# A change to a kernel

A Trainium2 kernel in raw Bass. Each change is traced through the code before it is run; then its result is given, and at the end why.

## The inputs

From the reference program:

~~~python
kernel_name = 'mk_decoder_preln_d4_seqx_r8_2d96be'
~~~

The reference program's inputs, by name, type and shape:

~~~text
x: float32 [4, 256, 256]
ctx_1024: float32 [4, 256, 128]
L0_attn_Wq: float32 [256, 256]
L0_attn_bq: float32 [256]
L0_attn_Wk: float32 [64, 256]
L0_attn_bk: float32 [64]
L0_attn_Wv: float32 [64, 256]
L0_attn_bv: float32 [64]
L0_attn_Wo: float32 [256, 256]
L0_attn_bo: float32 [256]
L0_xattn_in_proj_w: float32 [256, 128]
L0_xattn_conv_w: float32 [256, 1, 4]
L0_xattn_conv_b: float32 [256]
L0_xattn_x_proj_w: float32 [40, 256]
L0_xattn_dt_proj_w: float32 [256, 8]
L0_xattn_dt_proj_b: float32 [256]
L0_xattn_A_log: float32 [256, 16]
L0_xattn_D: float32 [256]
L0_ffn_ln1_w: float32 [256]
L0_ffn_wq: float32 [256, 2048]
L0_ffn_wk: float32 [256, 512]
L0_ffn_wv: float32 [256, 512]
L0_ffn_wo: float32 [2048, 256]
L0_ffn_ln2_w: float32 [256]
L0_ffn_gate_w: float32 [256, 8]
L0_ffn_w1: float32 [8, 256, 1024]
L0_ffn_w2: float32 [8, 1024, 256]
L0_ffn_w3: float32 [8, 256, 1024]
L1_attn_Wq: float32 [256, 256]
L1_attn_bq: float32 [256]
L1_attn_Wk: float32 [256, 256]
L1_attn_bk: float32 [256]
L1_attn_Wv: float32 [256, 256]
L1_attn_bv: float32 [256]
L1_attn_convq_w: float32 [256, 1, 3]
L1_attn_convq_b: float32 [256]
L1_attn_convk_w: float32 [256, 1, 3]
L1_attn_convk_b: float32 [256]
L1_attn_ssm_kernel: float32 [256, 256]
L1_attn_D_skip: float32 [256]
L1_attn_Wo: float32 [256, 256]
L1_attn_bo: float32 [256]
L1_xattn_in_proj_w: float32 [256, 128]
L1_xattn_conv_w: float32 [256, 4]
L1_xattn_conv_b: float32 [256]
L1_xattn_x_proj_w: float32 [40, 256]
L1_xattn_dt_proj_w: float32 [256, 8]
L1_xattn_dt_proj_b: float32 [256]
L1_xattn_A_log: float32 [256, 16]
L1_xattn_D: float32 [256]
L1_ffn_w_gating: float32 [2, 256, 1024]
L1_ffn_w_linear: float32 [1024, 256]
L2_attn_wq: float32 [512, 256]
L2_attn_wk: float32 [128, 256]
L2_attn_wv: float32 [64, 256]
L2_attn_wo: float32 [256, 256]
L2_attn_lambda_q1: float32 [8]
L2_attn_lambda_k1: float32 [8]
L2_attn_lambda_q2: float32 [8]
L2_attn_lambda_k2: float32 [8]
L2_xattn_Wq: float32 [256, 2048]
L2_xattn_Wk: float32 [128, 2048]
L2_xattn_Wv: float32 [128, 2048]
L2_xattn_Wo: float32 [2048, 256]
L2_xattn_gq: float32 [128]
L2_xattn_gk: float32 [128]
L2_ffn_ln1_w: float32 [256]
L2_ffn_ln2_w: float32 [256]
L2_ffn_kv_d_w: float32 [256, 64]
L2_ffn_q_d_w: float32 [256, 64]
L2_ffn_k_u_w: float32 [64, 128]
L2_ffn_v_u_w: float32 [64, 256]
L2_ffn_q_u_w: float32 [64, 128]
L2_ffn_rope_k_w: float32 [256, 128]
L2_ffn_rope_q_w: float32 [64, 128]
L2_ffn_o_w: float32 [256, 256]
L2_ffn_sh_gate: float32 [256, 128]
L2_ffn_sh_up: float32 [256, 128]
L2_ffn_sh_down: float32 [128, 256]
L2_ffn_r_gate: float32 [7, 256, 128]
L2_ffn_r_up: float32 [7, 256, 128]
L2_ffn_r_down: float32 [7, 128, 256]
L2_ffn_router_w: float32 [256, 7]
L2_ffn_router_b: float32 [7]
L3_attn_q_w: float32 [256, 256]
L3_attn_k_w: float32 [16, 256]
L3_attn_v_w: float32 [16, 256]
L3_attn_o_w: float32 [256, 256]
L3_xattn_Wq: float32 [128, 128]
L3_xattn_bq: float32 [128]
L3_xattn_Wk: float32 [128, 128]
L3_xattn_bk: float32 [128]
L3_ffn_gate_w: float32 [256, 768]
L3_ffn_up_w: float32 [256, 768]
L3_ffn_down_w: float32 [768, 256]
L3_ffn_gate_scale: float32 [768]
L3_ffn_up_scale: float32 [768]
L3_ffn_down_scale: float32 [256]
~~~

## The kernel

This version passes the check below. Parts that the changes do not touch are left out, as marked.

~~~python
import math
from contextlib import ExitStack
import numpy as np
import concourse.bass as bass
from concourse import mybir
F32 = mybir.dt.float32
F32R = mybir.dt.float32r
BF16 = mybir.dt.bfloat16
U32 = mybir.dt.uint32
U16 = mybir.dt.uint16
I32 = mybir.dt.int32
ALU = mybir.AluOpType
ACT = mybir.ActivationFunctionType
AX = mybir.AxisListType
P = 128
NB = 4
S = 256
D = 256
DC = 128
NT = NB * S // P
TOK = NB * S
# ... lines 22 to 65 left out
def pack_inputs(inp):
# ... lines 67 to 86 left out
    def spread(w):
# ... lines 88 to 90 left out
    out = {
# ... lines 92 to 94 left out
        "w_l0a": pk("l0a", dict(wqkv=kt(np.concatenate([spread(g[a + "Wq"]), g[a + "Wk"], g[a + "Wv"]]).T), wo=kt(spread(g[a + "Wo"].T)),
                                bqkv=first_row(np.concatenate([spread(g[a + "bq"]).ravel(), g[a + "bk"], g[a + "bv"]])), bo=first_row(g[a + "bo"]))),
# ... lines 97 to 104 left out
        "w_l2a": pk("l2a", dict(wq=kt(np.concatenate([spread(g[d + "wq"][:256]), spread(g[d + "wq"][256:])]).T),
                                wkv=kt(np.concatenate([g[d + "wk"], g[d + "wv"]]).T), wo=kt(spread(g[d + "wo"].T)),
# ... lines 107 to 139 left out
    def tick(self):
        self.sent += self.step
        return self.h, self.step
# ... lines 143 to 153 left out
        sb = self.buffers(ctx, "")
# ... lines 155 to 175 left out
    def sig(self, name, step=1):
        if name not in self.sigs:
            self.sigs[name] = Sig(self.nc, self.ctx, name, step)
        return self.sigs[name]
# ... lines 180 to 197 left out
        def sb(name, shape, dt=F32):
            return cx.enter_context(self.nc.sbuf_tensor(tag + name, shape, dt))
# ... lines 200 to 239 left out
class Norm:
    def __init__(self, k, cx, tag, dst, src):
        sb = k.buffers(cx, tag)
        self.k, self.dst, self.src = k, dst, src
        self.st, self.mv, self.r = sb("st", [P, NT, 6]), sb("mv", [P, NT, 2]), sb("r", [P, NT])
    def dve(self, rms, nth=1, half=False, collected=False):
# ... lines 246 to 270 left out
        for i in range(NT):
            if rms:
                dve.tensor_scalar(dst[:, i, :], src[:, i, :], r[:, i:i + 1], None, ALU.mult).then_inc(*xn.tick())
            else:
                dve.tensor_scalar(dst[:, i, :], src[:, i, :], mv[:, i, 0:1], r[:, i:i + 1],
                                  ALU.subtract, ALU.mult).then_inc(*xn.tick())
# ... lines 277 to 279 left out
class NormTwice:
    def __init__(self, k, cx, tag, xn, h, src):
        sb = k.buffers(cx, tag)
        self.k, self.xn, self.h, self.src = k, xn, h, src
        self.r, self.both = sb("r", [P, 2, NT]), sb("both", [P, NT])
    def dve(self):
# ... lines 286 to 299 left out
        for i in range(NT):
            dve.tensor_scalar(self.xn[:, i, :], self.src[:, i, :], k.mv[:, i, 0:1], self.both[:, i:i + 1],
                              ALU.subtract, ALU.mult).then_inc(*k.sig("normed").tick())
    def dve_first(self):
        k = self.k
        for i in range(NT):
            k.dve.tensor_scalar(self.h[:, i, :], self.src[:, i, :], k.mv[:, i, 0:1], self.r[:, 0, i:i + 1],
                                ALU.subtract, ALU.mult).then_inc(*k.sig("v").tick())
# ... lines 308 to 312 left out
class Turned:
    def __init__(self, k, dst, src, scale=None, busy=10, **cast):
        self.k, self.dst, self.src, self.scale, self.busy, self.cast = k, dst, src, scale, busy, cast
    def pe(self, ready):
        k, tp = self.k, self.k.sig("turned")
        k.warm(k.ps[:, 7, :], self.busy)
        for g, (c, t0) in enumerate(QUARTERS):
# ... lines 320 to 323 left out
    def act(self):
        k, tp, xa = self.k, self.k.sig("turned"), self.k.sig("turned_act")
        for g in (0, 3):
# ... lines 327 to 329 left out
            if self.scale is None:
                k.act.copy(out, k.ps[:, g, :], **self.cast).then_inc(*xa.tick())
# ... lines 332 to 360 left out
        last = k.pe.matmul(out, xT[:, c, t * P:(t + 1) * P], w[:, c, :], start=c == 0, stop=bias is None and c == n - 1)
    if bias is not None:
        last = k.pe.matmul(out, k.ones, bias, start=False, stop=True)
    last.then_inc(*k.sig("projected").tick())
def out_projection(k, tag, o, wo, acc, bias=None):
    with ExitStack() as cx:
        oT = k.buffers(cx, tag)("oT", [P, 2, TOK])
        turn = Turned(k, oT, o, busy=0)
# ... lines 369 to 374 left out
        def pe():
            for t in range(NT):
                turn.wait_tile(k.pe, t)
                project_pe(k, t, k.ps[:, (4 + t) % 8, 0:D], oT, wo, bias)
# ... lines 379 to 391 left out
class Scan:
    def __init__(self, k, cx, tag, wname):
        sb = k.buffers(cx, tag)
# ... lines 395 to 399 left out
        k, sb = self.k, self.k.buffers(cx, self.tag)
# ... lines 401 to 447 left out
    def act_step(self, n, bank):
        act, ac = self.k.act, self.chain
        if n in self.INNER:
            d, hf = divmod(n - self.INNER[0], 2)
            act.wait_ge(*self.in_ps(n - self.INNER[0] + 1))
            act.copy(self.xp[:, d, 2 * hf:2 * hf + 2, 3:3 + S], bank.rearrange("p (b s) -> p b s", s=S)).then_inc(*self.in_sb.tick())
# ... lines 454 to 457 left out
        if n in self.LOW:
            hf = n - self.LOW[0]
            act.wait_ge(*self.low_ps(hf + 1))
            act.copy(self.low[:, hf * HALF:(hf + 1) * HALF], bank[0:8, :]).then_inc(*self.low_sb.tick())
# ... lines 462 to 483 left out
    def dve_step(self, n, bank):
# ... lines 485 to 499 left out
        if n in self.ROWS:
# ... lines 501 to 507 left out
            dve.tensor_tensor(rest, bank[0:96, :], hb, ALU.subtract).then_inc(*self.bc_sb.tick())
# ... lines 509 to 513 left out
            dve.tensor_tensor(rest, rest, mb, ALU.subtract).then_inc(*v.tick())
# ... lines 515 to 542 left out
        k, sb = self.k, self.k.buffers(cx, self.tag)
# ... lines 544 to 606 left out
        sb = k.buffers(cx, tag)
# ... lines 608 to 646 left out
class Ssm:
    STEPS, RING, POOLED = 32, 3, range(5, 26)
    def __init__(self, k, cx, tag, wname):
        sb = k.buffers(cx, tag)
# ... lines 651 to 659 left out
        sb = self.k.buffers(cx, self.tag)
# ... lines 661 to 672 left out
    def act_inner(self, banks):
        k = self.k
        for d in range(2):
            for hf in range(2):
                k.act.wait_ge(*self.in_ps(2 * d + hf + 1))
                k.act.copy(self.xp[:, d, 2 * hf:2 * hf + 2, 3:3 + S], banks[2 * d + hf].rearrange("p (b s) -> p b s", s=S)).then_inc(*self.in_sb.tick())
# ... lines 679 to 709 left out
    def act_low(self, banks):
        for hf in range(2):
            self.k.act.wait_ge(*self.low_ps(hf + 1))
            self.k.act.copy(self.low[:, hf * HALF:(hf + 1) * HALF], banks[hf][0:40, :]).then_inc(*self.low_sb.tick())
# ... lines 714 to 760 left out
        k, sb = self.k, self.k.buffers(cx, self.tag)
# ... lines 762 to 860 left out
def small_attention(k, tag, hs, q, kk, vv, o, scan=None):
    pe, act, dve, pool, sp, ps = k.pe, k.act, k.dve, k.pool, k.sp, k.ps
    hd, R, PAR, NJ, KJ, KS, NB2, causal = hs.hd, hs.R, hs.PAR, hs.NJ, hs.KJ, hs.KS, hs.NB2, hs.causal
    H, K, NO, SPO, NU, NB_ = hs.H, 3 * hs.hd, len(hs.octets), len(hs.parts), len(hs.units), 3 if hs.causal else 2
# ... lines 865 to 871 left out
    cleared, hi_ok, lo_ok, dup_ok = k.sig("cleared"), k.sig("head_hi"), k.sig("head_lo"), k.sig("spread")
# ... lines 873 to 898 left out
    for kind in uses:
        for i, u in enumerate(uses[kind]):
            place[u] = kind, i
    SLOTS = 1 if scan else 2
    def ring(*u):
        kind, i = place[u]
        if kind == "others":
            return ps[:, 2:3, :]
        return ps[:, 2 * (i % SLOTS):2 * (i % SLOTS) + 2, :]
    def pair(*u):
        banks = ring(*u)
# ... lines 910 to 922 left out
    with ExitStack() as cx:
        sb = k.buffers(cx, tag)
# ... lines 925 to 928 left out
        PT, oT4, rinv = sb("probs", [P, 2, 2, 2, 4, S]), sb("oT4", [P, 2, 2, S]), sb("rinv", [P, 2, 2, 2, 4])
# ... lines 930 to 934 left out
        def at_pe():
            def turn(b, i):
                kind, x, m = turns[i]
                st = (sk if kind == "k" else sq)[:, :, :, :].bitcast(F32).rearrange("p t h r -> p t (h r)")
                banks = ring("turn", b, i)
# ... lines 940 to 947 left out
            def unit(b, u):
                z, (j, half) = b % 3, hs.units[u]
                banks = ring("unit", b, u)
# ... lines 951 to 965 left out
            def turn_rows(b):
                banks = ring("rows", b, 0)
# ... lines 968 to 1039 left out
        def at_act():
            def high(b, is_q):
# ... lines 1042 to 1045 left out
                act.copy(st[:, :, :, 0:hd], heads_of(src, b, n)).then_inc(*hi_ok.tick())
            def take_turned(b, i):
                kind, x, m = turns[i]
                dst, banks = (KT if kind == "k" else QT)[b % 3], ring("turn", b, i)
# ... lines 1050 to 1052 left out
                if m == 4:
                    act.copy(dst[:, x:x + 4, :].rearrange("p (a j) s -> p a (j s)", a=2), banks).then_inc(*t_sb.tick())
                else:
                    act.copy(dst[:, x:x + m, :].rearrange("p j s -> p (j s)"), banks[:, 0, 0:m * S]).then_inc(*t_sb.tick())
# ... lines 1057 to 1066 left out
            def copy_out(O):
# ... lines 1068 to 1070 left out
                act.copy(oT4[:, O % 2, :, :], pair("weigh", O, 0)).then_inc(*copied.tick())
# ... lines 1072 to 1088 left out
        def at_dve():
            def low(b, is_q):
                src, st, n, at = (q, sq, H, hd) if is_q else (kk, sk, KS, 2 * hd)
                dve.wait_ge(*hi_ok(2 * b + is_q + 1))
                dve.tensor_tensor(st[:, :, :, at:at + hd], heads_of(src, b, n), st[:, :, :, 0:hd].bitcast(F32), ALU.subtract).then_inc(*lo_ok.tick())
            def largest(b, u):
# ... lines 1095 to 1098 left out
                src = ring("unit", b, u)[:, :, 0:384] if causal else ring("unit", b, u)
# ... lines 1100 to 1103 left out
            def split_rows(b):
                src = ring("rows", b, 0)[0:H, 0, 0:S]
# ... lines 1106 to 1110 left out
                dve.scalar_tensor_tensor(mrow[:, 1, :], src, -1.0, mrow[:, 0, :].bitcast(F32), ALU.mult, ALU.subtract).then_inc(*max_taken.tick())
# ... lines 1112 to 1179 left out
def l0_attention(k, scan):
# ... lines 1181 to 1183 left out
    taken = k.sig("kv_taken")
    with ExitStack() as cx:
        sb = k.buffers(cx, "l0a_")
        qk, vv, o = sb("qk", [P, NT, 320]), sb("v", [P, NT, 8, 32]), sb("o", [P, NT, D])
        with ExitStack() as c2:
# ... lines 1189 to 1193 left out
            def at_pe():
# ... lines 1195 to 1202 left out
                pe.wait_ge(*taken(2))
                scan.pe_low(low)
                pe.wait_ge(*taken(6))
# ... lines 1206 to 1214 left out
            def rope(t):
# ... lines 1216 to 1226 left out
                dve.tensor_copy(vv[:, t, :, 0:8], src[:, 320:384].rearrange("p (h d) -> p h d", d=8)).then_inc(*taken.tick())
# ... lines 1228 to 1257 left out
def top2_weights(k, tag, pr, ne, cx):
    sb, dve, v = k.buffers(cx, tag), k.dve, k.sig("v")
# ... lines 1260 to 1263 left out
    src = pr
# ... lines 1265 to 1290 left out
    dve.tensor_tensor(pr[:, :, 0:ne], hot[0][:, :, 0:ne], hot[1][:, :, 0:ne], ALU.add).then_inc(*v.tick())
# ... lines 1292 to 1294 left out
        sb = k.buffers(cx, "l0f_")
# ... lines 1296 to 1299 left out
            def at_dve():
                norm.dve()
                turn.dve()
                norm.dve_first()
            k.act.wait_ge(*k.loaded("l0f"))
            k.dve.wait_ge(*k.loaded("l0f"))
            at_dve()
            norm.act()
            turn.act()
            turn.pe(k.sig("normed"))
            k.barrier()
        l0f_attention(k, h, xT, scan)
        with ExitStack() as c2:
            xn, slots = k.buffers(c2, "l0f_")("xn2", [P, NT, D]), Slots(k, c2)
            l0f_router(k, h, xT, xn, slots)
            l0f_experts(k, scan, h, xn, slots)
def l0f_attention(k, h, xT, scan):
    pe, act, dve, pool, sp, ps = k.pe, k.act, k.dve, k.pool, k.sp, k.ps
    hd, NG, N = 64, 8, 64
    w_hi, w_lo, x_hi, x_lo = k.sig("w_hi"), k.sig("w_lo"), k.sig("x_hi"), k.sig("x_lo")
    scale = 1.0 / math.sqrt(hd)
    slab_in, out_in = [k.sig("slab0", 16), k.sig("slab1", 16)], [k.sig("out0", 16), k.sig("out1", 16)]
# ... lines 1322 to 1327 stand in the diff
    def a_of(n):
        g, i = n // 8 + 1, n % 8
        return [(g, i)] if g < NG and (i in (0, 1, 3, 4) or g % 2 == 0) else []
    def nth(g, i):
        return 12 * (g // 2) + (8 + i + 1 - i // 3 if g % 2 else i + 1)
    def all_of(g):
        return nth(g, 4 if g % 2 else 7)
    def o_of(n):
        u = n - 6
        return [(u // 8, u % 8 // 2)] if u % 2 and 0 <= u < N else []
    STEPS = range(-8, N + 6)
    uses, place = [], {}
    for n in STEPS:
        uses += [("A", g, i) for g, i in a_of(n)] + scan.uses(n) + ([("V", n - 4, 0)] if 0 <= n - 4 < N else []) + [("O", g, i) for g, i in o_of(n)]
    for i, u in enumerate(uses):
        place[u] = i
    def ring(*u):
        return ps[:, 6 + place[u] % 2, :]
    def ring_free(*u):
        if place[u] < 2:
            return vc(0)
        kind, a, i = uses[place[u] - 2]
# ... lines 1350 to 1356 stand in the diff
            return v_sb(a + i - 5)
        return k_sb(a + i // 3 + 1) if i % 3 == 2 else q_sb(4 * a + i // 3 * 2 + i % 3 + 1)
    with ExitStack() as cx:
        sb = k.buffers(cx, "l0f_")
        slab, out_w = sb("slab", [P, 2, 1024]), sb("out_w", [P, 2, 512])
# ... lines 1362 to 1368 stand in the diff
            def project(g, i):
                bank = ring("A", g, i)
                if i == 0:
                    pe.wait_ge(*w_hi(g + 1))
                    pe.wait_ge(*w_lo(g + 1))
                if g == 0 and i % 3 == 0 and i < 6:
                    pe.wait_ge(*x_hi(i // 3 + 1))
                    pe.wait_ge(*x_lo(i // 3 + 1))
                pe.wait_ge(*ring_free("A", g, i))
                if i < 6:
                    hf, m2 = i // 3, i % 3
                    at, n = (512, P) if m2 == 2 else (0, D)
                    off, r = 0 if m2 == 2 else m2 * P, slice(hf * HALF, (hf + 1) * HALF)
                    terms = [(w, x, c) for c in range(2) for w, x in ((wh, xh), (wh, xl), (wl, xh))]
                    for j, (w, x, c) in enumerate(terms):
                        last = pe.matmul(bank, w[:, g % 2, at + c * n + off:at + c * n + off + P], x[:, c, r], start=j == 0, stop=j == 5)
                else:
                    w, t0 = slab[:, 0, 768:1024].rearrange("p (c n) -> p c n", c=2), 4 * (i - 6)
                    for t in range(4):
                        for c in range(2):
                            last = pe.matmul(bank[:, t * P:(t + 1) * P], xT[:, c, (t0 + t) * P:(t0 + t + 1) * P], w[:, c, :], start=c == 0, stop=c == 1)
                last.then_inc(*proj.tick())
            def score(u):
# ... lines 1392 to 1403 left out
                for i, (unit, mask) in enumerate(((k.identb, k.mask_qk), (k.ident_swap, k.mask_swap))):
# ... lines 1405 to 1407 left out
                last.then_inc(*scored.tick())
            def turn(u):
                pe.wait_ge(*normed(u + 1))
                if u:
                    pe.wait_ge(*t_act(u))
                    pe.wait_ge(*t_dve(u))
                for a in range(2):
                    for c in range(3):
                        last = pe.transpose(ps[:, 4 + a, c * P:(c + 1) * P], pr[:, u % 4, a, c * P:(c + 1) * P], k.ident)
                last.then_inc(*turned.tick())
            def weigh(u):
                g, b, p = split(u)
                bank = ring("V", u, 0)
                pe.wait_ge(*t_act(u + 1))
                pe.wait_ge(*t_dve(u + 1))
                pe.wait_ge(*v_sb(2 * (g // 2) + 2))
                pe.wait_ge(*ring_free("V", u, 0))
                for kt in range(2):
                    for a in range(2):
                        last = pe.matmul(bank[64 * a:64 * a + 64, kt * P:S], vt[:, g // 2 % 2, 2 * b + kt, a * hd:(a + 1) * hd], pT[:, u % 2, a, kt * S:kt * S + S - kt * P],
                                         start=kt == 0, stop=kt == 1, tile_position=(0, 64 * a))
                last.then_inc(*product.tick())
# ... lines 1430 to 1442 stand in the diff
                    score(n)
                for g, i in a_of(n):
                    project(g, i)
                for u in scan.uses(n):
                    scan.pe_step(n, ring(*u), ring_free(*u))
                if 0 <= n - 3 < N:
                    turn(n - 3)
                if 0 <= n - 4 < N:
                    weigh(n - 4)
                for g, i in o_of(n):
                    project_back(g, i)
        def at_act():
            def exponent(u):
                act.wait_ge(*peaked(u + 1))
                if u >= 4:
                    act.wait_ge(*turned(u - 3))
                for a in range(2):
                    for qt in range(2):
                        r = slice(0, P) if qt == 0 else slice(P, 384)
                        last = act.activation(pr[:, u % 4, a, r], ps[:, 2 * (u % 2) + a, r], ACT.Exp, scale=scale,
                                              bias=neg[:, u % 4, qt, a:a + 1], accum_out=tot[:, u % 4, qt, a:a + 1])
                last.then_inc(*weighed.tick())
            def take(g, i):
                act.wait_ge(*proj(nth(g, i)))
                bank = ring("A", g, i)
                if i < 6:
                    if i == 0 and g >= 2:
                        act.wait_ge(*scored(8 * (g - 1)))
                    act.copy(qT[:, g % 2, i % 3, i // 3 * HALF:(i // 3 + 1) * HALF], bank).then_inc(*q_sb.tick())
                else:
                    if g >= 4:
                        act.wait_ge(*product(8 * (g - 2)))
                    act.copy(vt[:, g // 2 % 2, 4 * (i - 6):4 * (i - 5), :].rearrange("p t d -> p (t d)"), bank).then_inc(*v_sb.tick())
            def take_turned(u):
                act.wait_ge(*turned(u + 1))
                if u >= 2:
                    act.wait_ge(*product(u - 1))
                act.copy(pT[:, u % 2, 0, :], ps[:, 4, 0:384]).then_inc(*t_act.tick())
# ... lines 1481 to 1489 stand in the diff
                    act.wait_ge(*proj(all_of(g - 2)))
                n = 512 if g % 2 else 768
                act.copy(wh[:, g % 2, 0:n], slab[:, g % 2, 0:n]).then_inc(*w_hi.tick())
# ... lines 1493 to 1500 stand in the diff
                    if i == 3 and g + 1 < NG:
                        high(g + 1)
                if scan.uses(n):
                    scan.act_step(n, ring("P", n, 0))
                if 0 <= n < N:
                    exponent(n)
                if not scan.uses(n):
                    scan.act_step(n, None)
                if 0 <= n - 3 < N:
                    take_turned(n - 3)
                if 0 <= n - 4 < N:
                    take_out(n - 4)
            k.root_table()
        def at_dve():
            def largest(u):
                dve.wait_ge(*scored(u + 1))
                if u >= 4:
                    dve.wait_ge(*weighed(u - 3))
                banks, m = ps[:, 2 * (u % 2):2 * (u % 2) + 2, :], neg[:, u % 4, :, :]
                dve.tensor_reduce(m[:, 0, :], banks[:, :, 0:P], AX.X, ALU.max).then_inc(*vc.tick())
                dve.tensor_reduce(m[:, 1, :], banks[:, :, P:P + S], AX.X, ALU.max).then_inc(*vc.tick())
                dve.wait_ge(*vc.now())
                dve.tensor_scalar(m, m, -scale, None, ALU.mult).then_inc(*peaked.tick())
            def take_k(g, i):
                dve.wait_ge(*proj(nth(g, i)))
                if g >= 4:
                    dve.wait_ge(*scored(8 * (g - 2)))
                dve.tensor_copy(kT[:, g // 2 % 2, i // 3 * HALF:(i // 3 + 1) * HALF], ring("A", g, i)).then_inc(*k_sb.tick())
            def invert(u):
                dve.wait_ge(*weighed(u + 1))
                dve.reciprocal(tot[:, u % 4, :, :], tot[:, u % 4, :, :]).then_inc(*inverse.tick())
            def take_turned(u):
                dve.wait_ge(*turned(u + 1))
# ... lines 1534 to 1539 stand in the diff
                if g:
                    dve.wait_ge(*added(4 * (g - 1) + i + 1))
                dve.tensor_tensor(hv, hv, ring("O", g, i), ALU.add).then_inc(*added.tick())
                if g == NG - 1:
                    k.statistics(h, [2 * i, 2 * i + 1], added(4 * g + i + 1))
                    if i == 3:
                        k.aggregate()
            for hf in range(2):
                r = slice(hf * HALF, (hf + 1) * HALF)
                dve.wait_ge(*x_hi(hf + 1))
                dve.tensor_tensor(xl[:, :, r], xT[:, :, r], xh[:, :, r].bitcast(F32), ALU.subtract).then_inc(*x_lo.tick())
            scan.dve_first()
            for n in STEPS:
                for g, i in a_of(n):
                    if i % 3 == 2 and i < 6:
                        take_k(g, i)
                if 0 <= n < N:
                    largest(n)
                if 0 <= n - 1 < N:
# ... lines 1559 to 1564 stand in the diff
        def at_pool():
            def low(g):
# ... lines 1567 to 1578 stand in the diff
                        r = slice(0, P) if qt == 0 else slice(P, 384)
                        last = pool.tensor_scalar(pr[:, u % 4, a, r], pr[:, u % 4, a, r], tot[:, u % 4, qt, a:a + 1], None, ALU.mult)
                last.then_inc(*normed.tick())
        def at_sp():
            def load_slab(g):
                if g >= 2:
                    sp.wait_ge(*proj(all_of(g - 2)))
                    sp.wait_ge(*w_lo(g - 1))
                n = 512 if g % 2 else 1024
                sp.dma_start(slab[:, g % 2, 0:n], k.dram["g_l0f"][g, :, 0:n]).then_inc(*slab_in[g % 2].tick())
            load_slab(0)
            for g in range(NG):
                if g + 1 < NG:
                    load_slab(g + 1)
                if g >= 2:
                    sp.wait_ge(*out_ps(4 * (g - 1)))
                sp.dma_start(out_w[:, g % 2, :], k.dram["g_l0f"][g, :, 1024:1536]).then_inc(*out_in[g % 2].tick())
            for s in (slab_in[0](4), slab_in[1](4), out_in[0](4), out_in[1](4)):
                sp.wait_ge(*s)
        at_pe()
        at_act()
        at_dve()
# ... lines 1601 to 1604 left out
class Slots:
    def __init__(self, k, cx):
        sb = k.buffers(cx, "l0f_")
# ... lines 1608 to 1610 left out
        self.before, self.again, self.limit, self.block = sb("before", [P, P]), sb("again", [P, 8, NT]), sb("limit", [P, 4]), sb("block", [P, NBLK])
# ... lines 1612 to 1632 left out
    def dve(self, pr):
# ... lines 1634 to 1642 left out
        src = pr
# ... lines 1644 to 1657 left out
        dve.tensor_tensor(s["exc"][:, :, :], s["inc"][:, :, :], s["cnt"][:, :, :], ALU.subtract).then_inc(*counted.tick())
# ... lines 1659 to 1667 left out
        step(dve.tensor_tensor(s["base"][:, :], s["end"][:, :], s["blocks"][:, :], ALU.subtract))
# ... lines 1669 to 1679 left out
def l0f_router(k, h, xT, xn, slots):
    w, v = k.w["l0f"], k.sig("v")
    pe, act, dve = k.pe, k.act, k.dve
    pj, taken, ex = k.sig("projected"), k.sig("q_taken"), k.sig("router_exp")
    with ExitStack() as cx:
        sb = k.buffers(cx, "l0f_")
        pr, mx = sb("pr", [P, NT, 8]), sb("mx", [P, NT])
# ... lines 1687 to 1695 left out
        def at_act():
            norm.act()
            turn.act()
            act.wait_ge(*taken(1))
            act.activation(pr[:, :, :], pr[:, :, :], ACT.Exp).then_inc(*ex.tick())
        def at_dve():
# ... lines 1702 to 1707 left out
            dve.tensor_tensor(pr[:, :, :], ps, bc(mx), ALU.subtract).then_inc(*taken.tick())
            dve.wait_ge(*ex(1))
            slots.dve(pr)
# ... lines 1711 to 1715 left out
def l0f_experts(k, scan, h, xn, slots):
# ... lines 1717 to 1721 left out
    spread, stored, fetched = k.sig("rows_spread", 16), [k.sig("blk0", 16), k.sig("blk1", 16)], [k.sig(f"fetched{t}", 16) for t in range(NT)]
    x_ps, x_hi, x_lo, w_hi, w_lo = k.sig("x_ps"), k.sig("x_hi"), k.sig("x_lo"), k.sig("w_hi"), k.sig("w_lo")
    up1, up3, relu, gated = k.sig("up1"), k.sig("up3"), k.sig("relu"), k.sig("gated")
    down, taken, added = k.sig("down"), k.sig("out_copied"), k.sig("added")
# ... lines 1726 to 1731 left out
    with ExitStack() as cx:
        sb = k.buffers(cx, "l0f_")
# ... lines 1734 to 1741 left out
        def at_pe():
# ... lines 1743 to 1750 left out
            def up(n):
# ... lines 1752 to 1755 left out
                for i, (at, ready, free) in enumerate(((0, up1, relu), (512, up3, gated))):
# ... lines 1757 to 1767 left out
            def downward(n):
# ... lines 1769 to 1771 left out
                if s == 0 and j >= 2:
                    pe.wait_ge(*taken(j - 1))
# ... lines 1774 to 1795 left out
        def at_act():
            def cut(n):
# ... lines 1798 to 1800 left out
                act.copy(wh[:, n % 3, :], raw[:, n % 4, :]).then_inc(*w_hi.tick())
# ... lines 1802 to 1807 left out
            def take_out(j):
# ... lines 1809 to 1811 left out
                act.copy(yb[:, j % 2, :, :].rearrange("p q d -> p (q d)"), ps[:, 4 + j % 2, :]).then_inc(*taken.tick())
# ... lines 1813 to 1831 left out
        def at_dve():
            def low_rows(j):
                dve.wait_ge(*x_hi(2 * j + 2))
                for c in range(2):
                    dve.scalar_tensor_tensor(xl[:, j % 2, c, :], ps[:, 6, c * BLOCK:(c + 1) * BLOCK], w["ln2"][:, c:c + 1],
                                             xh[:, j % 2, c, :].bitcast(F32), ALU.mult, ALU.subtract).then_inc(*x_lo.tick())
# ... lines 1838 to 1860 left out
        def at_pool():
            pool.wait_ge(*k.loaded("clear"))
            for r in range(2):
                for t in range(NT):
                    pool.indirect_dma_start(xs, bass.IndirectOffsetOnAxis(slots.slot[:, r, t:t + 1], 0), xn[:, t, :], None).then_inc(*spread.tick())
            for n in range(NS + 1):
                if n < NS:
# ... lines 1868 to 1870 left out
                    pool.tensor_tensor(wl[:, n % 3, :], raw[:, n % 4, :], wh[:, n % 3, :].bitcast(F32), ALU.subtract).then_inc(*w_lo.tick())
# ... lines 1872 to 1875 left out
        def at_sp():
# ... lines 1877 to 1888 left out
            def store(j):
                sp.wait_ge(*taken(j + 1))
                sp.dma_start(block_rows(ys, j), yb[:, j % 2, :, :]).then_inc(*stored[j % 2].tick())
            for n in range(NS + 3):
# ... lines 1893 to 1896 left out
                if n == 1:
                    sp.wait_ge(*spread(2 * NT))
# ... lines 1899 to 1914 left out
        prior = Prior(k, cx)
# ... lines 1916 to 1937 left out
class Prior:
    def __init__(self, k, cx):
        sb = k.buffers(cx, "prior_")
# ... lines 1941 to 1950 left out
    def pe(self):
        k, pe = self.k, self.k.pe
        pe.wait_ge(*k.loaded("l3x"))
        for z, n in enumerate(("wq", "wk")):
# ... lines 1955 to 1960 left out
        for g, (c, t0) in enumerate(QUARTERS):
# ... lines 1962 to 1965 left out
    def act(self):
# ... lines 1967 to 1977 left out
        for g, (c, t0) in enumerate(QUARTERS):
            act.wait_ge(*self.p_ps(g + 1))
            act.copy(self.aT[:, c, t0 * P:(t0 + 4) * P], k.ps[:, 4 + g, :]).then_inc(*self.turned.tick())
# ... lines 1981 to 1998 left out
class Quantise:
    def __init__(self, k, sb):
        self.k, self.M, self.I, self.limit = k, sb("M", [P, 3, HALF]), sb("I", [P, 3, HALF]), sb("limit", [P, 1])
# ... lines 2002 to 2006 left out
        act, I = self.k.act, self.I[:, slot, :]
# ... lines 2008 to 2011 left out
        act.activation(I, src, ACT.Square, scale=2.0 ** 50).then_inc(*self.sq.tick())
        act.wait_ge(*self.sq(2 * n + 1))
        act.activation(I, I, ACT.Relu, bias=self.limit[:, 0:1]).then_inc(*self.sq.tick())
# ... lines 2015 to 2027 left out
        dve, M, I, v = self.k.dve, self.M[:, slot, :], self.I[:, slot, :], self.k.sig("v")
# ... lines 2029 to 2043 left out
    def pool_out(self, dst, slot, n):
        self.k.pool.wait_ge(*self.round(n + 1))
        self.k.pool.tensor_tensor(dst, self.I[:, slot, :], self.M[:, slot, :], ALU.subtract).then_inc(*self.done.tick())
# ... lines 2047 to 2049 left out
        sb = k.buffers(cx, "l1f_early_")
# ... lines 2051 to 2077 left out
def l1_attention(k):
    w, v = k.w["l1a"], k.sig("v")
    pe, act, dve, pool, ps = k.pe, k.act, k.dve, k.pool, k.ps
    pj, taken, padded, conv = k.sig("projected"), k.sig("q_taken"), k.sig("cleared"), k.sig("conv")
    turned, kv_sb, f_ps, f_sb, kern_ps, kern_sb = k.sig("turned"), k.sig("kv_taken"), k.sig("freq_ps"), k.sig("freq_sb"), k.sig("kern_ps"), k.sig("kern_sb")
    pre, prod_d, prod_p, y_ps, y_ok = k.sig("pool_chain"), k.sig("prod_dve"), k.sig("prod_pool"), k.sig("y_ps"), k.sig("y_ready")
    with ExitStack() as cx:
        sb = k.buffers(cx, "l1a_")
# ... lines 2086 to 2091 left out
        with ExitStack() as c2:
# ... lines 2093 to 2098 left out
            def at_pe():
                turn.pe(k.sig("normed"))
                turn.wait_tile(pe, 7)
                for i, (n, dst, off, d, hf) in enumerate(JOBS):
                    if i >= 8:
                        pe.wait_ge(*taken(i - 7))
# ... lines 2105 to 2107 left out
                pe.wait_ge(*taken(5))
                k.warm(ps[:, 0, :], 60)
            def at_act():
# ... lines 2111 to 2113 left out
                for i, (n, dst, off, d, hf) in enumerate(JOBS):
                    act.wait_ge(*pj(i + 1))
                    act.activation(dst[:, d, 2 * hf:2 * hf + 2, off:off + S], ps[:, (4 + i) % 8, :].rearrange("p (b s) -> p b s", s=S),
                                   ACT.Identity, bias=w["b" + n][:, d:d + 1]).then_inc(*taken.tick())
                    if i % 2 == 1 and i // 2 + 1 < HERE:
                        early.act(i // 2 + 1)
            def at_dve():
# ... lines 2121 to 2125 left out
                for d in range(2):
                    dve.wait_ge(*taken(2 * d + 2))
# ... lines 2128 to 2134 left out
                    dve.wait_ge(*taken(4 + 2 * d + 2))
# ... lines 2136 to 2141 left out
                    dve.wait_ge(*taken(8 + 2 * d + 2))
# ... lines 2143 to 2151 left out
        with ExitStack() as c2:
# ... lines 2153 to 2161 left out
            def at_pe():
                for i, (lt, b0) in enumerate(TURNS):
# ... lines 2164 to 2174 left out
                for i, (cs, f, hf) in enumerate(FREQ):
# ... lines 2176 to 2185 left out
                for i, (d, b0) in enumerate(BACK):
                    for b in range(2):
                        for n, (cs, f) in enumerate([(cs, f) for cs in range(2) for f in range(2)]):
# ... lines 2189 to 2193 left out
            def at_act():
                for i, (lt, b0) in enumerate(TURNS):
                    act.wait_ge(*turned(i + 1))
                    act.copy(flat(kvT[:, lt, b0:b0 + 2, :]), ps[:, i, :]).then_inc(*kv_sb.tick())
                early.act(6)
                for i, (cs, f, hf) in enumerate(FREQ):
                    act.wait_ge(*f_ps(i + 1))
                    act.copy(flat(Xf[:, cs, f, 2 * hf:2 * hf + 2, :]), ps[:, (6 + i) % 8, :]).then_inc(*f_sb.tick())
# ... lines 2202 to 2208 left out
            def at_dve():
# ... lines 2210 to 2216 left out
                for f in range(2):
# ... lines 2218 to 2221 left out
                    dve.tensor_tensor(Y[:, 0, f], Y[:, 0, f], tm[:, 0], ALU.subtract).then_inc(*prod_d.tick())
# ... lines 2223 to 2225 left out
                for i, (d, b0) in enumerate(BACK):
# ... lines 2227 to 2261 left out
def l1_ffn(k):
# ... lines 2263 to 2267 left out
    with ExitStack() as cx:
        sb = k.buffers(cx, "l1f_")
# ... lines 2270 to 2290 left out
        N = 16
        def mine(n):
            return n % 2 == 1
        def at_pe():
            def up(n):
                hf, f = n // 8, n % 8
                r, fs = slice(hf * HALF, (hf + 1) * HALF), slice(f * P, (f + 1) * P)
                for i, (wt, ready, free) in enumerate(((wg, gate_ps, g_sb), (wu, lin_ps, u_sb))):
# ... lines 2299 to 2311 left out
            for n in range(N):
# ... lines 2313 to 2317 left out
        def at_act():
            def take(n):
# ... lines 2320 to 2323 left out
                act.copy(gb[:, j, :], ps[:, (2 * n) % 6, :]).then_inc(*g_sb.tick())
# ... lines 2325 to 2329 left out
            def take_out(t):
# ... lines 2331 to 2333 left out
                act.copy(ob[:, t % 2, :], ps[:, 6 + t % 2, 0:D]).then_inc(*o_sb.tick())
            for n in range(N + 1):
                if n < N:
# ... lines 2337 to 2344 left out
        def at_dve():
# ... lines 2346 to 2362 left out
            for n in range(N + 1):
                if n < N:
# ... lines 2365 to 2373 left out
        def at_pool():
            for n in range(N + 1):
# ... lines 2376 to 2388 left out
def l2_attention(k):
# ... lines 2390 to 2395 left out
    with ExitStack() as cx:
        sb = k.buffers(cx, "l2a_")
        qq, kk, vv, oo = sb("q", [P, 2 * NT, D]), sb("k", [P, 2 * NT, 64]), sb("v", [P, NT, 8, 32]), sb("o", [P, 2 * NT, D])
        lam, l1, l2 = sb("lam", [P, 1]), sb("lt", [1, 2, 8]), sb("ls", [1, 2])
        with ExitStack() as c2:
# ... lines 2401 to 2437 left out
            def at_dve():
# ... lines 2439 to 2453 left out
                dve.tensor_tensor(l2[:, 0:1], l2[:, 0:1], l2[:, 1:2], ALU.subtract).then_inc(*lam_sub.tick())
# ... lines 2455 to 2474 left out
def l2_cross(k):
    w, vc = k.w["l2x"], k.sig("v")
    pe, act, dve, pool, sp, ps = k.pe, k.act, k.dve, k.pool, k.sp, k.ps
    hd, H, N = 128, 16, NB * 16
# ... lines 2479 to 2485 left out
    p_ps, p_sb, product, o_sb, out_ps, added = k.sig("turned"), k.sig("probs_taken"), k.sig("product"), k.sig("out_copied"), k.sig("out_ps"), k.sig("added")
# ... lines 2487 to 2494 left out
    place = {u: i for i, u in enumerate(uses)}
# ... lines 2496 to 2510 left out
    with ExitStack() as cx:
        sb = k.buffers(cx, "l2x_")
# ... lines 2513 to 2532 left out
        pr, pT, oT = sb("probs", [P, 3, 2, S]), sb("pT", [P, 2, 2, S]), sb("oT", [P, 2, S])
        def at_pe():
# ... lines 2535 to 2587 left out
            def turn_probs(n):
# ... lines 2589 to 2591 left out
                for kt in range(2):
                    for qt in range(2):
                        last = pe.transpose(ps[:, 2 + n % 2, kt * S + qt * P:kt * S + (qt + 1) * P], pr[:, n % 3, qt, kt * P:(kt + 1) * P], k.ident)
                last.then_inc(*p_ps.tick())
            def weigh(n):
# ... lines 2597 to 2602 left out
                for kt in range(2):
                    last = pe.matmul(ps[:, 4, n % 2 * S:(n % 2 + 1) * S], ctx[:, 2 * b + kt, :], pT[:, n % 2, kt, :], start=kt == 0, stop=kt == 1)
                last.then_inc(*product.tick())
            def out_product(n):
# ... lines 2607 to 2612 left out
                for qt in range(2):
                    last = pe.matmul(ps[:, 5, qt * D:(qt + 1) * D], oT[:, n % 2, qt * P:(qt + 1) * P], wvo[:, h, :], start=h == 0 and qt == 0, stop=h == H - 1 and qt == 1)
                last.then_inc(*out_ps.tick())
            for it, s in STEPS + [(NB + 1, s) for s in range(4)]:
# ... lines 2617 to 2619 left out
                if 0 <= m < N:
                    score(m)
                if 0 <= m - 2 < N:
                    turn_probs(m - 2)
                if 0 <= m - 3 < N:
                    weigh(m - 3)
                if 0 <= m - 4 < N:
# ... lines 2627 to 2631 left out
        def at_act():
            def exponent(n):
# ... lines 2634 to 2637 left out
                for qt in range(2):
                    act.activation(pr[:, n % 3, qt, :], ps[:, n % 2, qt * S:(qt + 1) * S], ACT.Exp, scale=rs[:, b % 2, 1, qt, h:h + 1],
                                   bias=neg[:, n % 3, qt:qt + 1], accum_out=tot[:, n % 3, qt:qt + 1]).then_inc(*weighed.tick())
            def copy_out(n):
                act.wait_ge(*product(n + 1))
                if n >= 2:
                    act.wait_ge(*out_ps(n - 1))
                act.copy(oT[:, n % 2, :], ps[:, 4, n % 2 * S:(n % 2 + 1) * S]).then_inc(*o_sb.tick())
            def take_queries(b, i):
# ... lines 2647 to 2651 left out
                act.copy(QT[b % 2][:, 2 * i:2 * i + 2, :].rearrange("p h s -> p (h s)"), bank("queries", b, i)).then_inc(*q_sb.tick())
                act.wait_ge(*k_sum(2 * b + i // 4 + 1))
                act.activation(sq[:, 2 * i:2 * i + 2, :].rearrange("p h s -> p (h s)"), bank("queries", b, i), ACT.Square).then_inc(*q_sq.tick())
            def take_out_weights(i):
                act.wait_ge(*vo_ps(i + 1))
                act.copy(wvo[:, 2 * i:2 * i + 2, :].rearrange("p h n -> p (h n)"), bank("outw", 0, i)).then_inc(*vo_sb.tick())
# ... lines 2658 to 2661 left out
            for it, s in STEPS + [(NB + 1, s) for s in range(4)]:
                m = H * (it - 1) + s
                if 0 <= m < N:
                    exponent(m)
                if 0 <= m - 3 < N:
# ... lines 2667 to 2676 left out
        def at_dve():
# ... lines 2678 to 2683 left out
            def take_probs(n):
# ... lines 2685 to 2687 left out
                dve.tensor_copy(pT[:, n % 2, :, :].rearrange("p k s -> p (k s)"), ps[:, 2 + n % 2, :]).then_inc(*p_sb.tick())
# ... lines 2689 to 2691 left out
            def add(b):
                xv = k.x[:, 2 * b:2 * b + 2, :].rearrange("p t n -> p (t n)")
                dve.wait_ge(*out_ps(H * (b + 1)))
# ... lines 2695 to 2740 left out
            for it, s in STEPS + [(NB + 1, s) for s in range(4)]:
# ... lines 2742 to 2744 left out
                if 0 <= m < N:
# ... lines 2746 to 2749 left out
                if 0 <= m - 2 < N:
                    take_probs(m - 2)
                if 0 <= m < N:
# ... lines 2753 to 2769 left out
        def at_pool():
# ... lines 2771 to 2776 left out
            def normalise(n):
                pool.wait_ge(*inverse(n + 1))
                pool.tensor_tensor(pr[:, n % 3, :, :], pr[:, n % 3, :, :], rc[:, n % 3, :].unsqueeze(2).to_broadcast([P, 2, S]), ALU.mult).then_inc(*normed.tick())
# ... lines 2780 to 2797 left out
def l2_ffn(k):
# ... lines 2799 to 2803 left out
    with ExitStack() as cx:
        sb = k.buffers(cx, "l2f_")
        h, xT = sb("h", [P, NT, D]), sb("xT", [P, 2, TOK])
        with ExitStack() as c1:
# ... lines 2808 to 2810 left out
            with ExitStack() as c2:
# ... lines 2812 to 2818 left out
                def at_pe():
                    turn.pe(normed)
                    turn.wait_tile(pe, 7)
                    for z, name in enumerate(("kvd", "qd")):
# ... lines 2823 to 2838 left out
                def at_act():
                    norm.act()
                    turn.act()
                    for i in range(4):
                        act.wait_ge(*low_ps(i + 1))
                        act.copy(lo[:, i // 2, i % 2 * HALF:(i % 2 + 1) * HALF], ps[0:64, 4 + i, :]).then_inc(*low_sb.tick())
                    act.wait_ge(*ones_ok(1))
                    for t in range(NT):
                        act.wait_ge(*pj(3 * t + 3))
                        act.copy(qk5[:, t, 1, :, 0:8], heads(banks(t)[1][:, 0:128], 8)).then_inc(*kv_sb.tick())
                        act.copy(vv[:, t, :, 0:16], heads(banks(t)[1][:, 128:384], 16)).then_inc(*v_sb.tick())
# ... lines 2850 to 2878 left out
        pr, cw = sb("pr", [P, NT, 8]), sb("cw", [P, NT, 8])
# ... lines 2880 to 2884 left out
        l2f_router(k, h, xT, pr, cw)
        l2f_experts(k, h, xT, cw, ew, ew_in, raw)
def l2f_router(k, h, xT, pr, cw):
# ... lines 2888 to 2890 left out
    with ExitStack() as cx:
        xn = k.buffers(cx, "l2f_")("xn2", [P, NT, D])
        norm, turn = Norm(k, cx, "l2f_rn2", xn, h), Turned(k, xT, xn, w["ln2"])
        p7 = pr[:, :, 0:7]
# ... lines 2895 to 2904 left out
        def at_dve():
# ... lines 2906 to 2912 left out
            top2_weights(k, "l2f_t2", pr, 7, cx)
# ... lines 2914 to 2919 left out
def l2f_experts(k, h, xT, cw, ew, ew_in, raw):
# ... lines 2921 to 2924 left out
    with ExitStack() as cx:
        sb = k.buffers(cx, "l2f_")
# ... lines 2927 to 2932 left out
        def at_pe():
            def up(n):
# ... lines 2935 to 2938 left out
                for i, (ready, free) in enumerate(((up1, gated), (up3, hidden))):
# ... lines 2940 to 3029 left out
def l3_attention(k):
# ... lines 3031 to 3033 left out
    with ExitStack() as cx:
        sb = k.buffers(cx, "l3a_")
        q, kk, vv, o = sb("q", [P, NT, D]), sb("k", [P, NT, 16]), sb("v", [P, NT, 1, 32]), sb("o", [P, NT, D])
        with ExitStack() as c2:
# ... lines 3038 to 3046 left out
            def at_act():
                norm.act()
                turn.act()
                for t in range(NT):
                    act.wait_ge(*pj(t + 1))
                    act.copy(q[:, t, :], ps[:, (4 + t) % 8, 0:256]).then_inc(*q_sb.tick())
# ... lines 3053 to 3067 left out
def l3_cross(k, aT):
    v, pe, act, dve, ps = k.sig("v"), k.pe, k.act, k.dve, k.ps
    o_ps = k.sig("out_ps")
    with ExitStack() as cx:
        sb = k.buffers(cx, "l3x_")
# ... lines 3073 to 3103 left out
def l3_ffn(k, w8):
# ... lines 3105 to 3108 left out
    F = 6
    with ExitStack() as cx:
        sb = k.buffers(cx, "l3f_")
# ... lines 3112 to 3115 left out
        M, I = sb("M", [P, 3, HALF]), sb("I", [P, 2, HALF])
        with ExitStack() as c2:
            xn = k.buffers(c2, "l3f_")("xn", [P, NT, D])
            norm, turn = Norm(k, c2, "l3f_", xn, k.x), Turned(k, None, xn)
            def high(eng, g):
# ... lines 3121 to 3123 left out
                (act.copy if eng is act else dve.tensor_copy)(out, ps[:, g, :]).then_inc(*(x_hi if eng is act else v).tick())
            def low(g):
                c, t0 = QUARTERS[g]
                dve.tensor_tensor(xl[:, c, t0 * P:(t0 + 4) * P], ps[:, g, :], xh[:, c, t0 * P:(t0 + 4) * P].bitcast(F32), ALU.subtract).then_inc(*x_lo.tick())
# ... lines 3128 to 3147 left out
        N = 2 * F
        def at_pe():
            def up(n):
                hf, f = n // F, n % F
                r, fs = slice(hf * HALF, (hf + 1) * HALF), slice(f * P, (f + 1) * P)
                for i, (wt, ready, free) in enumerate(((wg, up1, th), (wu, up3, hidden))):
# ... lines 3154 to 3167 left out
            for n in range(N):
# ... lines 3169 to 3176 left out
        def at_act():
            def high_part(n):
                act.wait_ge(*hidden(n + 1))
                act.copy(part(hh, n), hf_[:, n % 2, :]).then_inc(*h_hi.tick())
            for n in range(N):
# ... lines 3182 to 3189 left out
            high_part(N - 1)
        def at_dve():
# ... lines 3192 to 3202 left out
            def low_part(n):
                dve.wait_ge(*h_hi(n + 1))
                dve.tensor_tensor(part(hl, n), hf_[:, n % 2, :], part(hh, n).bitcast(F32), ALU.subtract).then_inc(*gated.tick())
# ... lines 3206 to 3211 left out
            for n in range(N):
# ... lines 3213 to 3217 left out
            low_part(N - 1)
# ... lines 3219 to 3273 left out
~~~

## The check

Each version is built for the chip and then run in the instruction-level simulator with its race detector on. The run must end, and the outputs must be finite and agree with the reference within bounds. A version can fail by a data race, a semaphore race, a deadlock, NaN or inf, wrong values, a read of memory that it has not written, or a refusal by the build. The simulator fills memory that was never written with NaN and refuses most reads of bytes that still belong to an earlier tile.

## Change 1, to the kernel above

~~~diff
--- before.py
+++ after.py
@@ -1322,6 +1322,7 @@
     proj, q_sb, k_sb, v_sb = k.sig("projected"), k.sig("q_taken"), k.sig("k_taken"), k.sig("v_ready")
     scored, peaked, weighed, inverse, normed = k.sig("scored"), k.sig("unit_max"), k.sig("weighed"), k.sig("inverse"), k.sig("out_normed")
     turned, t_act, t_dve = k.sig("stack_turned"), k.sig("stack_act"), k.sig("stack_dve")
+    o_lo, ow_hi, ow_lo = k.sig("head_lo"), k.sig("head_hi"), k.sig("spread")
     product, taken, out_ps, added, vc = k.sig("product"), k.sig("out_copied"), k.sig("out_ps"), k.sig("added"), k.sig("v")
     def split(u):
         return u // 8, u // 2 % 4, u % 2
@@ -1350,7 +1351,7 @@
         if kind == "P":
             return scan.emptied(a)
         if kind == "V":
-            return taken(a + 1)
+            return o_lo(a + 1)
         if kind == "O":
             return added(4 * a + i + 1)
         if i >= 6:
@@ -1362,7 +1363,9 @@
         wh, wl = sb("slab_h", [P, 2, 768], F32R), sb("slab_l", [P, 2, 768], F32R)
         xh, xl = sb("xTh", [P, 2, TOK], F32R), sb("xTl", [P, 2, TOK], F32R)
         qT, kT, vt = sb("qT", [P, 2, 2, TOK]), sb("kT", [P, 2, TOK]), sb("v", [P, 2, NT, 2 * hd])
-        oT, pr, pT = sb("oT", [P, 3, 2, S]), sb("probs", [P, 4, 2, 384]), sb("probsT", [P, 2, 2, 384])
+        oh, ol = sb("oT_h", [P, 2, 2, S], F32R), sb("oT_l", [P, 2, 2, S], F32R)
+        owh, owl = sb("out_wh", [P, 2, 512], F32R), sb("out_wl", [P, 2, 512], F32R)
+        pr, pT = sb("probs", [P, 4, 2, 384]), sb("probsT", [P, 2, 2, 384])
         scan.prepare(cx)
         neg, tot = sb("neg", [P, 4, 2, 2]), sb("tot", [P, 4, 2, 2])
         def at_pe():
@@ -1430,13 +1433,13 @@
             def project_back(g, i):
                 bank = ring("O", g, i)
                 if i == 0:
-                    pe.wait_ge(*out_in[g % 2](g // 2 + 1))
-                pe.wait_ge(*taken(8 * g + 2 * i + 2))
+                    pe.wait_ge(*ow_lo(g + 1))
+                pe.wait_ge(*o_lo(8 * g + 2 * i + 2))
                 pe.wait_ge(*ring_free("O", g, i))
                 for t in range(2):
-                    for c in range(2):
-                        last = pe.matmul(bank[:, t * D:(t + 1) * D], oT[:, (4 * g + i) % 3, c, t * P:(t + 1) * P], out_w[:, g % 2, c * D:(c + 1) * D],
-                                         start=c == 0, stop=c == 1)
+                    for j, (o, w, c) in enumerate([(o, w, c) for c in range(2) for o, w in ((oh, owh), (oh, owl), (ol, owh))]):
+                        last = pe.matmul(bank[:, t * D:(t + 1) * D], o[:, (4 * g + i) % 2, c, t * P:(t + 1) * P], w[:, g % 2, c * D:(c + 1) * D],
+                                         start=j == 0, stop=j == 5)
                 last.then_inc(*out_ps.tick())
             for n in STEPS:
                 if 0 <= n < N:
@@ -1481,9 +1484,14 @@
             def take_out(u):
                 g, b, p = split(u)
                 act.wait_ge(*product(u + 1))
-                if p == 0 and u >= 6:
-                    act.wait_ge(*out_ps(u // 2 - 2))
-                act.copy(oT[:, u // 2 % 3, p, :], ring("V", u, 0)[:, 0:S]).then_inc(*taken.tick())
+                if p == 0 and u >= 4:
+                    act.wait_ge(*out_ps(u // 2 - 1))
+                act.copy(oh[:, u // 2 % 2, p, :], ring("V", u, 0)[:, 0:S]).then_inc(*taken.tick())
+            def high_out(g):
+                act.wait_ge(*out_in[g % 2](g // 2 + 1))
+                if g >= 2:
+                    act.wait_ge(*out_ps(4 * (g - 1)))
+                act.copy(owh[:, g % 2, :], out_w[:, g % 2, :]).then_inc(*ow_hi.tick())
             def high(g):
                 act.wait_ge(*slab_in[g % 2](g // 2 + 1))
                 if g >= 2:
@@ -1493,8 +1501,11 @@
             for hf in range(2):
                 act.copy(xh[:, :, hf * HALF:(hf + 1) * HALF], xT[:, :, hf * HALF:(hf + 1) * HALF]).then_inc(*x_hi.tick())
             high(0)
+            high_out(0)
             scan.act_first()
             for n in STEPS:
+                if n % 8 == 6 and n // 8 + 1 < NG:
+                    high_out(n // 8 + 1)
                 for g, i in a_of(n):
                     if i % 3 != 2:
                         take(g, i)
@@ -1534,6 +1545,9 @@
                 if u >= 2:
                     dve.wait_ge(*product(u - 1))
                 dve.tensor_copy(pT[:, u % 2, 1, :], ps[:, 5, 0:384]).then_inc(*t_dve.tick())
+            def low_out(u):
+                dve.wait_ge(*taken(u + 1))
+                dve.tensor_tensor(ol[:, u // 2 % 2, u % 2, :], ring("V", u, 0)[:, 0:S], oh[:, u // 2 % 2, u % 2, :].bitcast(F32), ALU.subtract).then_inc(*o_lo.tick())
             def add(g, i):
                 hv = h[:, 2 * i:2 * i + 2, :].rearrange("p t d -> p (t d)")
                 dve.wait_ge(*out_ps(4 * g + i + 1))
@@ -1559,6 +1573,8 @@
                     invert(n - 1)
                 if 0 <= n - 3 < N:
                     take_turned(n - 3)
+                if 0 <= n - 4 < N:
+                    low_out(n - 4)
                 scan.dve_step(n, ring("P", n, 0) if scan.uses(n) else None)
                 for g, i in o_of(n):
                     add(g, i)
@@ -1567,12 +1583,18 @@
                 pool.wait_ge(*w_hi(g + 1))
                 n = 512 if g % 2 else 768
                 pool.tensor_tensor(wl[:, g % 2, 0:n], slab[:, g % 2, 0:n], wh[:, g % 2, 0:n].bitcast(F32), ALU.subtract).then_inc(*w_lo.tick())
+            def low_out_weights(g):
+                pool.wait_ge(*ow_hi(g + 1))
+                pool.tensor_tensor(owl[:, g % 2, :], out_w[:, g % 2, :], owh[:, g % 2, :].bitcast(F32), ALU.subtract).then_inc(*ow_lo.tick())
             low(0)
             low(1)
             scan.pool_first()
+            low_out_weights(0)
             for u in range(N):
                 if u % 8 == 4 and u // 8 + 2 < NG:
                     low(u // 8 + 2)
+                if u % 8 == 6 and u // 8 + 1 < NG:
+                    low_out_weights(u // 8 + 1)
                 pool.wait_ge(*inverse(u + 1))
                 for a in range(2):
                     for qt in range(2):
~~~

### Trace

1. The hunks in order.
 - New names: `o_lo` is "head_lo", `ow_hi` is "head_hi", `ow_lo` is "spread".
 - `ring_free` for "V" waits `o_lo(a + 1)` in place of `taken(a + 1)`; this concerns PSUM banks 6 and 7.
 - Buffers: `oT` (3 slots) goes; `oh`, `ol`, `owh`, `owl` come, 2 slots each, F32R.
 - PE `project_back`: waits `ow_lo` and `o_lo`; six F32R products per half instead of two.
 - ACT `take_out`: writes `oh` slot `u // 2 % 2`, with a changed `out_ps` wait. New `high_out(g)` writes `owh`.
 - ACT calls `high_out(0)` before the loop, then `high_out(n // 8 + 1)` in the loop when `n % 8 == 6`.
 - DVE: new `low_out(u)` writes `ol` from the V bank and `oh`, called at step n for u = n-4.
 - Pool: new `low_out_weights(g)` writes `owl`, called for g = 0 before the loop and for `u // 8 + 1` at `u % 8 == 6`.

2. V bank. Does the bank stay intact until both readers finish? ACT copies it and ticks `taken`; DVE waits `taken(u + 1)`, reads and ticks `o_lo`; the next user of that bank waits `o_lo(a + 1)`. The ACT read precedes the DVE read, so the two engines do not meet in one bank either. Closed by `dve.wait_ge(*taken(u + 1))`.

3. `oh` and `ol` with two slots. Is a slot reused too early? For u = 4 the block is 2 and its slot is 0; the wait is `out_ps(1)`, the completion of block 0. For u = 62, block 31, the wait is `out_ps(30)`, which covers block 29 in the same slot. `low_out` follows `taken` and inherits this. The p = 1 half follows p = 0 on ACT. Closed by `act.wait_ge(*out_ps(u // 2 - 1))`.

4. Can that wait lock up? Block k-2 is projected at n = 2(k-2)+7 = u+3, while `take_out(u)` runs at n = u+4. That projection needs `o_lo(u - 2)`, produced on DVE at step u+1. V of step n sits two places behind a use such as A of step n, or a use of an earlier step, never behind P of step n, because a step has at most one A and one P ahead of V. No cycle shows in these lines. Whether `scan.act_step(n)` ever waits for `scan.dve_step(n)`, which now stands behind `low_out(n - 4)`, depends on lines left out.

5. Operand legality. ACT and Pool writing F32R from F32, and subtraction with a bitcast F32 operand, stay within SBUF for Pool. `low_out` has one PSUM input and one SBUF input; the Trainium skill's PSUM page allows VectorE one PSUM tensor input. In `project_back`, the t = 1 half's `start` clears the bank's bits after t = 0 has finished accumulating, and does not clear data. No fault here.

6. Space. `oT` took 3·2·256·4 = 6144 bytes per partition; the four new buffers take 4096 each, 16384 together, so growth is 10240 bytes. The scan's buffers are left out, so the total cannot be formed.

7. Reload of `out_w`. SP waits `out_ps(4 * (g - 1))` before loading g into slot g % 2. Those projections waited on `ow_lo` for g-2, hence on Pool's read of `out_w`, and that in turn on ACT's copy. This closes if `ow_hi` and `ow_lo` counts match g one for one, which is the next question.

8. How many times does ACT call `high_out`, and with what g? STEPS is `range(-8, N + 6)`, from -8 to 69. The guard is `n % 8 == 6 and n // 8 + 1 < NG`. Matching n are -2, 6, 14, ..., 62. At n = 62, 62 // 8 + 1 = 8, excluded. At n = 6, g = 1; at n = 54, g = 7. At n = -2, Python gives -2 % 8 = 6 and -2 // 8 = -1, so g = 0 and `high_out(0)` is called. But `high_out(0)` was already called just before `scan.act_first()`. So group 0 is copied twice.

9. Is the second copy harmless because the data are equal? At n = -2 it writes `owh[:, 0, :]` again. Its only waits are `out_in[0](1)`, already met, and none for g < 2 on `out_ps`. Pool's `low_out_weights(0)` waits `ow_hi(1)`, met by the first copy, and then reads `owh[:, 0, :]`. What would order that read before the second write? ACT between the two copies waits on `proj`, which reaches Pool only through `w_lo` from `low(0)` and `low(1)`; both stand before `low_out_weights(0)`, so they say nothing of its completion. The first consumer of `ow_lo(1)` is `project_back(0, 0)` at n = 7. No printed line makes the write at n = -2 wait for the Pool read. The write and the read of the same SBUF bytes on two engines are unordered.

10. The counts also shift. After n = -2 `ow_hi` stands at 2 with only group 0 copied. Pool at u = 6 calls `low_out_weights(1)` and waits `ow_hi(2)`, which is already met. The real write of `owh[:, 1, :]` is ACT's `high_out(1)` at n = 6. Pool's previous work is u = 5, reached through `inverse(6)`, from `weighed(6)`, from `exponent(5)` at ACT step 5. That precedes `high_out(1)` on ACT, so nothing orders the write before Pool's read. The read may find stale or unwritten bytes, and in any schedule is unordered with the write. Every later g repeats this: Pool needs count g+1, and that count is reached by the copy of g-1.

11. Could this be a semaphore race instead? `ow_hi` is ticked only by ACT, in its own order, so the increments do not compete; the count is simply one ahead of its meaning. The accesses it should protect are what collide.

12. Pool's own guard: u starts at 0, so u = 6 gives g = 1 and u = 54 gives g = 7; there is no extra call there. DVE's `low_out` runs u = 0 to 63 once each. The defect is confined to ACT's negative step.

13. Weighing. The duplicate `high_out(0)` at n = -2 is certain, since it follows from Python's floor division. It first leaves an ACT write of `owh` slot 0 unordered with Pool's read, and then lets Pool read slot 1 without waiting for its write. An unwritten read of `owh[:, 1, :]` is possible but depends on timing, while the lack of ordering does not. Space and the hidden scan waits are lesser unknowns. The forecast is a data race on `owh` between ACT and Pool.

Verdict before the run: it fails with a data race (chance of passing: 4 in 100).

### Result

The version failed with a data race.

~~~text
RaceCondition: Single-core race (core 0)
READ(l0f_out_wh) without proper synchronization with prior op WRITE(l0f_out_wh) which is Activation instruction #213, but this READ is only synchronized with Activation instructions through #211.
Prior Instruction I-6043 : ACT TensorCopy wait:S[s_out0]>=16 out=[dt.float32r@l0f_out_wh_set:[[1024, 128], [1, 512]]] in=[dt.float32@l0f_out_w_set:[[1024, 128], [1, 512]]]  update:S[s_head_hi]++1
Current Instruction I-8003 :  PL TensorTensor wait:S[s_head_hi]>=9 out=[dt.float32r@l0f_out_wl_set:[[1024, 128], [1, 512]]] in=[dt.float32@l0f_out_w_set:[[1024, 128], [1, 512]], dt.float32@l0f_out_wh_set:[[1024, 128], [1, 512]]] op=AluOpType.subtract  update:S[s_spread]++1
~~~

## Trying a fix

Steps 8 and 9 found it. Activation instruction #213 is I-6043, the second `high_out(0)` at n = -2. Pool's I-8003, waiting `s_head_hi` at 9 or more, is synchronized only through #211. A guard against negative n restores one copy per group, which also removes step 10's shift.

~~~diff
--- before.py
+++ after.py
@@ -1505,5 +1505,5 @@
             scan.act_first()
             for n in STEPS:
-                if n % 8 == 6 and n // 8 + 1 < NG:
+                if n >= 0 and n % 8 == 6 and n // 8 + 1 < NG:
                     high_out(n // 8 + 1)
                 for g, i in a_of(n):
~~~

With the guard, ACT calls `high_out` once for each g from 0 to 7, so `ow_hi(g + 1)` names the copy of group g. For g from 2 on, `out_ps(4 * (g - 1))` is produced at PE step 8(g-1)+5, before the ACT step that waits for it. The build already accepted the buffers. The remaining risk is a lock-up if a left-out part of `scan.act_step(n)` waits for `scan.dve_step(n)`. That is less likely than a pass. Chance of passing: 90 in 100.

The patched version passed the check.

The run reports no race and no lock-up in the patched version, and that the count is no longer shifted follows from the guard; the forecast's lock-up risk was a guess at left-out scan lines. The guard cures the fault, since it leaves one copy and one tick per group. It gives up no part of the change, only the redundant copy. The patched version was not run on a chip.

## Why change 1 failed

The rule comes from the message: a read needs synchronization with the prior write of its bytes. A wait for a count orders the reader behind the copy that it counts and what is ordered before that copy, but not behind a later copy. Before the change no such copy existed: PE read `out_w` directly behind `out_in`, one load per group.

Rewriting slot 0 repeats identical values, but the slot 1 misordering could harm a chip (not run): the Trainium skill's architecture page calls unsynced concurrent access a real hazard.

The trace in hindsight. Steps 8 and 9 decided it.

Step 9 is false in one detail: "through `w_lo` from `low(0)` and `low(1)`". Before the copy at n = -2, ACT takes only group 0 results, and `project(0, 0)` waits `w_lo(1)`, so the printed waits reach only `low(0)`. `low(1)` instead waits `w_hi(2)`, from `high(1)` at n = -5. The missing order remains.

Step 4's "at most one A and one P ahead of V" rests on `scan.uses`, which is left out; step 4 also left the hidden scan waits open, and step 6 the space total. The patched version's pass settles space and deadlock for the build and simulator.

Step 10's shifted count is a second fault that the message does not show; the patched version lacks it.

To carry over. When a prologue call is paired with a loop whose range starts below zero, evaluate the guard at the negative steps with Python's floor division and modulo, then match producer ticks to the consumer's expected count.
